# Bidirectional row LSTM with projection, residual, channel selection and masked depthwise bottleneck

A Trainium2 kernel in raw Bass, and a series of changes to it. Each change is traced through the code, then its result is given.

`build` runs the kernel as a chain of phases, each with its own `Block` of engine programs that order one another through counted semaphores. `recurrence` steps an LSTM over the 96 image rows in both directions and stores its states to `h_rows`; `projection` loads them back through four `h_in` buffers, multiplies by `wp` into PSUM and keeps `y` and its statistics. `residual` normalises `y`, adds the input through six `x_in` buffers, and writes a thresholded mask into a view of `stats`, which four sync DMAs store to `mask_rows` and count in `masks_stored`. `selection` and `gather` pick the channels and pack their weights into `wt`. `bottleneck` clears its buffers on gpsimd, reads the masks back, and adds the masked products to the output, once or twice according to `passes`.

## The inputs

The reference program's inputs, by name, type and shape:

~~~text
x: float32 [8, 48, 96, 96]
L0_conv_w_f: float32 [192, 96, 3, 3]
L0_conv_b_f: float32 [192]
L0_conv_w_b: float32 [192, 96, 3, 3]
L0_conv_b_b: float32 [192]
L0_conv_w_proj: float32 [48, 96]
L0_conv_gamma: float32 [48]
L0_conv_beta: float32 [48]
L1_conv_w_pw1: float32 [288, 48]
L1_conv_bn1_g: float32 [288]
L1_conv_bn1_b: float32 [288]
L1_conv_bn1_m: float32 [288]
L1_conv_bn1_v: float32 [288]
L1_conv_w_dw: float32 [288, 1, 3, 3]
L1_conv_bnd_g: float32 [288]
L1_conv_bnd_b: float32 [288]
L1_conv_bnd_m: float32 [288]
L1_conv_bnd_v: float32 [288]
L1_conv_w_pw2: float32 [48, 288]
L1_conv_bn2_g: float32 [48]
L1_conv_bn2_b: float32 [48]
L1_conv_bn2_m: float32 [48]
L1_conv_bn2_v: float32 [48]
L1_conv_w_mask: float32 [1, 48]
L1_conv_b_mask: float32 [1]
L1_conv_w_sal: float32 [288, 48]
L1_conv_b_sal: float32 [288]
~~~

## The kernel

This version passes the check below. Parts that the changes do not touch are left out, as marked.

~~~python
from contextlib import ExitStack
import numpy as np
import concourse.bass as bass
from concourse import mybir
F32 = mybir.dt.float32
F32R = mybir.dt.float32r
I32 = mybir.dt.int32
BF16 = mybir.dt.bfloat16
ACT = mybir.ActivationFunctionType
ALU = mybir.AluOpType
AX = mybir.AxisListType
B, C, H, W = 8, 48, 96, 96
HB = B // 2
HC = 48
HID = 288
P = 128
LO, HI = 0, 64
PX = H * W
NH = HB * W
WP = W + 2
HG = 96
NG = HID // HG
TOPK = 144
EPS = 1e-5
S1, T1, TAP, SD, TD, W2, NPAR = 0, 1, 2, 11, 12, 13, 64
UNITS = 3
UC = 64
CH = 8
CPX = CH * W
NCH = H // CH
X1_PART = 16 * W
CONSTS = 3 * P + HG + 2 * UNITS * UC
ROW_B = B
P_IMAGES = (0, 4, 1, 5)
D_UNITS = (ROW_B, 2, 6, 3, 7)
D_IMAGES = D_UNITS[1:]
GROUPS = (0, 2, 1, 3)
W_A = 0
W_B = W_A + HB * P
W_DG = W_B + HB * 32
# ... lines 41 to 43 left out
W_PRM = W_B2 + 2 * P
W_PRF = W_PRM + 13 * (B + 1)
W_PRB = W_PRF + 4 * len(P_IMAGES)
W_ZT = W_PRB + 4
WCOLS = W_ZT + 1
# ... lines 49 to 51 left out
def recurrence(nc, x_steps, w_gates, w_kinds, h_rows):
    STEPS = H
    SETS = 8
    FULL = B * WP
    XC = 16
    XR = C - XC
    KEEP = 40.0
    with ExitStack() as ctx:
        def sb(name, shape, dt=F32):
            return ctx.enter_context(nc.sbuf_tensor(name, shape, dt))
        def sem(name):
            return ctx.enter_context(nc.semaphore(name))
# ... lines 64 to 79 left out
        gates = [[ctx.enter_context(nc.psum_tensor(f"gates{p}{d}", [P, 2, 512], F32)) for d in range(2)] for p in range(2)]
# ... lines 81 to 101 left out
        block = ctx.enter_context(nc.Block())
        def turns(eng, body):
            body(0, True, False)
            with eng.Fori(1, STEPS // 2 - 1) as i:
                body(i, False, False)
            body(STEPS // 2 - 1, False, True)
        def load_weights(eng, d):
# ... lines 109 to 113 left out
            even, last = 48 + 2 * XC, 112
            eng.dma_start(w_raw[base:base + HC, 0:3], src(0, 1, HC, 0, each)).then_inc(w_loaded[d], 16)
            eng.dma_start(w_raw[base + HC:base + HI, 0:3], src(48, 2, XC, 0, each)).then_inc(w_loaded[d], 16)
            for n in range(2):
                eng.dma_start(w_raw[base + n:base + 32:2, 3:6], src(even, 2, 16, 0, each)).then_inc(w_loaded[d], 16)
# ... lines 119 to 126 left out
        def _(sp):
# ... lines 128 to 132 left out
            def load_next(t, e):
                for d in range(2):
                    sp.dma_start(sig_o[e][HI * d + HC:HI * d + HI], x_steps[t, HI * d:HI * d + XC]).then_inc(next_in[e], 16)
            def shift(e):
                high = [x_both[e][HI * d:HI * d + HI:2].bitcast(F32).rearrange("p b w -> p (b w)") for d in range(2)]
# ... lines 138 to 144 left out
            def store_h(i, e):
                for d in range(2):
                    two = i if d == 0 else i * -1 + (H // 2 - 1)
                    sp.dma_start(h_rows[two, HC * d:HC * d + HC, e if d == 0 else 1 - e],
                                 h_new[e][HI * d:HI * d + HC]).then_inc(h_stored[e], 16)
            load_raw(0, 0)
            sp.wait_ge(dve_clear, 1)
# ... lines 152 to 154 left out
            for d in range(2):
                sp.dma_start(h_new[1][HI * d + HC:HI * d + HI], x_steps[0, HI * d:HI * d + XC]).then_inc(first_in, 16)
            sp.wait_ge(w_clear, 1)
            load_weights(sp, 0)
# ... lines 159 to 167 left out
            for e in range(2):
                sp.wait_ge(x_ready, e + 1)
                shift(e)
                load_raw(2 + e, e)
            def body(i, first=False, raw=True, last=False):
                for e in range(2):
                    t = 2 * i + e
                    if not (first and e == 0):
                        if not (last and e == 1):
                            sp.wait_ge(x_ready, t + 2)
                            shift(1 - e)
                        sp.wait_ge(h_ready, 2 * t)
                        store_h(i - 1 + e, 1 - e)
                        if not last:
                            load_next(t + 2, 1 - e)
                        if raw or (not last and e == 0):
                            load_raw(t + 3, 1 - e)
# ... lines 185 to 194 left out
        def _(pe):
            pe.wait_ge(w_high_ready, 1)
            pe.wait_ge(w_low_ready, 2)
            pe.wait_ge(ones_ready, 2)
            def product(p, d, m, w, n, moving, start=False, stop=False):
                own = slice(HI * d, HI * d + HI)
                return nc.tensor.matmul(gates[p][d][:, m, 0:NH], w[own, n, m, :], moving[own], start=start, stop=stop)
            def body(i, first, last):
                for e in range(2):
                    for p in range(2):
# ... lines 205 to 239 left out
        def _(act):
            act.wait_ge(w_clear, 1)
            load_weights(act, 1)
            for d in range(2):
                act.wait_ge(w_loaded[d], 176)
            nc.scalar.activation(w_high[:], w_raw[:], ACT.Copy).then_inc(w_high_ready, 1)
            act.wait_ge(pool_clear, 4)
            def gate(out, p, d, m, col, func):
                at = slice(HI * d, HI * d + HC)
                return nc.scalar.activation(out[at], gates[p][d][col:col + HC, m, 0:NH].rearrange("p (b w) -> p b w", b=HB), func)
            def body(i, first, last):
                for e in range(2):
                    for p in range(2):
                        q = 4 * i + 2 * e + p
                        for d in range(2):
                            act.wait_ge(if_summed[d], q + 1)
                            gate(sig_f[p], p, d, 0, HI, ACT.Sigmoid).then_inc(sf_ready, 1)
                        for d in range(2):
                            gate(sig_i[p], p, d, 0, 0, ACT.Sigmoid)
                        for d in range(2):
                            act.wait_ge(go_summed[d], q + 1)
                            gate(tanh_g[p], p, d, 1, 0, ACT.Tanh).then_inc(tg_ready, 1)
                        for d in range(2):
                            o = gate(sig_o[e][:, halves(p)], p, d, 1, HI, ACT.Sigmoid)
                        o.then_inc(so_ready, 1)
                        act.wait_ge(cell_ready, q + 1)
                        nc.scalar.activation(tanh_c[p][:], cell[p][:], ACT.Tanh).then_inc(tc_ready, 1)
            turns(act, body)
        @block.vector
        def _(dve):
# ... lines 270 to 281 left out
            def finish_x(u, e):
                dve.wait_ge(x_cast, u + 1)
                nc.vector.scalar_tensor_tensor(x_both[e][:, :, 1:1 + W], x_both[e][:, :, 1:1 + W].bitcast(F32), minus[:, 0:1],
                                               x_raw[e][:], ALU.mult, ALU.add).then_inc(x_ready, 1)
            def split(q, e, p):
                b = halves(p)
# ... lines 288 to 298 left out
            dve.wait_ge(kinds_loaded, 64)
            nc.vector.tensor_scalar(w_part[:], w_high[:, 7].bitcast(F32), kinds[:, 1:2], None, ALU.mult).then_inc(w_part_ready, 1)
            nc.vector.tensor_tensor(w_low[:, 0:7], w_raw[:, 0:7], w_high[:, 0:7].bitcast(F32), ALU.subtract).then_inc(w_low_ready, 1)
            dve.wait_ge(w_part_ready, 1)
            nc.vector.scalar_tensor_tensor(w_low[:, 7], w_raw[:, 7], kinds[:, 0:1], w_part[:], ALU.mult, ALU.add).then_inc(w_low_ready, 1)
            cast_x(1, 1, 32)
            finish_x(1, 1)
            dve.wait_ge(pool_clear, 4)
            dve.wait_ge(cell_clear, 6)
            def body(i, first, last):
                for e in range(2):
                    for p in range(2):
                        t = 2 * i + e
                        q = 2 * t + p
                        if p == 0 and not (first and e == 0) and not (last and e == 1):
                            finish_x(t + 1, 1 - e)
                        dve.wait_ge(sf_ready, 2 * q + 2)
                        if not (first and e == 0):
                            dve.wait_ge(cell_ready, q - 1)
                        nc.vector.tensor_tensor(f_c[p][:], sig_f[p][:], cell[p][:], ALU.mult).then_inc(fc_ready, 1)
                        if p == 1 and not last:
                            cast_x(t + 2, e, 32 * (i + 2))
                        dve.wait_ge(tg_ready, 2 * q + 2)
                        nc.vector.tensor_tensor(i_g[p][:], sig_i[p][:], tanh_g[p][:], ALU.mult).then_inc(ig_ready, 1)
                        dve.wait_ge(fc_ready, q + 1)
                        dve.wait_ge(ig_ready, q + 1)
                        nc.vector.tensor_tensor(cell[p][:], f_c[p][:], i_g[p][:], ALU.add).then_inc(cell_ready, 1)
                        dve.wait_ge(tc_ready, q + 1)
                        dve.wait_ge(so_ready, q + 1)
                        if p == 0:
                            if not (last and e == 1):
                                dve.wait_ge(next_in[e], 32 * (i + 1))
                            at_least(dve, h_stored[e], 32 * i)
                        nc.vector.tensor_tensor(h_new[e][:, halves(p)], sig_o[e][:, halves(p)], tanh_c[p][:],
                                                ALU.mult).then_inc(h_ready, 1)
                        dve.wait_ge(h_ready, q + 1)
                        if not (last and e == 1):
                            split(q, e, p)
            turns(dve, body)
        @block.gpsimd
        def _(pool):
            for e in range(2):
                for d in range(2):
                    ones = nc.gpsimd.memset(x_last[e][HI * d + XR:HI * d + HI].bitcast(F32), 1.0)
                ones.then_inc(ones_ready, 1)
            pool.wait_ge(ones_ready, 2)
            for p in range(2):
                nc.gpsimd.memset(cell[p][:], 0.0).then_inc(cell_clear, 1)
            pool.wait_ge(cell_clear, 2)
            for d in range(2):
                rest = slice(HI * d + HC - 16, HI * d + HI)
                for p in range(2):
                    nc.gpsimd.memset(sig_i[p][rest], 0.0)
                    nc.gpsimd.memset(tanh_g[p][rest], 0.0)
                    nc.gpsimd.memset(sig_f[p][rest], 1.0)
                    nc.gpsimd.memset(cell[p][rest], KEEP).then_inc(pool_clear, 1)
            pool.wait_ge(pool_clear, 4)
            for d in range(2):
                for p in range(2):
                    nc.gpsimd.memset(cell[p][HI * d + HC - 16:HI * d + HC], 0.0).then_inc(cell_clear, 1)
def projection(nc, h_rows, w_proj, y, stats):
    ROWS, BUFS = 2, 4
    TURN = ROWS * BUFS
    with ExitStack() as ctx:
        def sem(name):
            return ctx.enter_context(nc.semaphore(name))
        wp = ctx.enter_context(nc.sbuf_tensor("wp", [P, 64], F32))
        h_in = [ctx.enter_context(nc.sbuf_tensor(f"h_in{n}", [P, ROWS, B, W], F32)) for n in range(BUFS)]
        ps = ctx.enter_context(nc.psum_tensor("proj", [P, TURN, 512], F32))
        wp_loaded, gaps_zero = sem("wp_loaded"), sem("gaps_zero")
        h_loaded = [sem(f"h_loaded{n}") for n in range(BUFS)]
        row_summed, row_kept, row_measured = sem("row_summed"), sem("row_kept"), sem("row_measured")
        block = ctx.enter_context(nc.Block())
        @block.sync
        def _(sp):
            sp.wait_ge(gaps_zero, 1)
            for d in range(2):
                sp.dma_start(wp[HC * d:HC * d + HC], w_proj[HI * d:HI * d + HC]).then_inc(wp_loaded, 16)
            def body(i, first):
                for n in range(BUFS):
                    if first:
                        sp.wait_ge(gaps_zero, n + 2)
                    r = TURN * i + ROWS * n
                    at_least(sp, row_summed, r - TURN + ROWS)
                    sp.dma_start(h_in[n][0:2 * HC], h_rows[BUFS * i + n]).then_inc(h_loaded[n], 16)
            body(0, True)
            with sp.Fori(1, H // TURN) as i:
                body(i, False)
        @block.tensor
        def _(pe):
            pe.wait_ge(wp_loaded, 32)
            def body(i, first):
                for k in range(TURN):
                    if k % ROWS == 0:
                        pe.wait_ge(h_loaded[k // ROWS], 16 * i + 16)
                    at_least(pe, row_kept, TURN * (i - 1) + k + 1)
                    for half in range(2):
                        mm = nc.tensor.matmul(ps[64 * half:64 * half + 64, k, 0:NH], wp[:],
                                              h_in[k // ROWS][:, k % ROWS, HB * half:HB * half + HB, :],
                                              start=True, stop=True)
                    mm.then_inc(row_summed, 1)
            body(0, True)
            with pe.Fori(1, H // TURN) as i:
                body(i, False)
        @block.scalar
        def _(act):
            with act.Fori(0, H // TURN) as i:
                for k in range(TURN):
                    act.wait_ge(row_summed, TURN * i + k + 1)
                    nc.scalar.activation(y[:, :, bass.ds(TURN * i + k, 1), :],
                                         ps[:, k, 0:NH].rearrange("p (b r w) -> p b r w", b=HB, r=1),
                                         ACT.Identity).then_inc(row_kept, 1)
        @block.vector
        def _(dve):
            nc.vector.memset(wp[96:128], 0.0).then_inc(gaps_zero, 1)
            for n in range(BUFS):
                nc.vector.memset(h_in[n][96:128], 0.0).then_inc(gaps_zero, 1)
            with dve.Fori(0, H // TURN) as i:
                for k in range(TURN):
                    dve.wait_ge(row_kept, TURN * i + k + 1)
                    nc.vector.bn_stats(stats[:, bass.ds((TURN * i + k) * 6, 6)],
                                       y[:, :, bass.ds(TURN * i + k, 1), :]).then_inc(row_measured, 1)
            dve.wait_ge(row_measured, H)
def residual(nc, y, stats, consts, norms, x_lanes, sums, folded, prefetch, w_mask, b_mask, mask_rows, masks_stored):
    PART = X1_PART
    PARTS = HB * PX // PART
    BUFS = 6
    AHEAD = 3
    BLOCK = 512
    BLOCKS = PX // BLOCK
    with ExitStack() as ctx:
        def sb(name, shape, dt=F32):
            return ctx.enter_context(nc.sbuf_tensor(name, shape, dt))
        def sem(name):
            return ctx.enter_context(nc.semaphore(name))
        pairing = sb("pairing", [P, P])
        nv = sb("nv", [P, 4, 8])
        half_stat = sb("half_stat", [P, 2])
        moments = sb("moments", [P, 2])
        root = sb("root", [P, 8])
        ratio = sb("ratio", [P, 8])
        tmp = sb("tmp", [P, 8])
        w_one = sb("w_one", [P, 63])
        limit = sb("limit", [P, 2])
        x_in = [sb(f"x_in{n}", [P, PART]) for n in range(BUFS)]
        masks = stats[:, 0:BLOCK].bitcast(BF16).rearrange("p (h x) -> p h x", h=2)
        part_sums = sb("part_sums", [P, PARTS])
        ps = ctx.enter_context(nc.psum_tensor("moment_ps", [P, 2], F32))
        logits = ctx.enter_context(nc.psum_tensor("logits", [P, 2, BLOCK], F32))
        one_clear, mask_loaded, limit_ready, logits_done, masks_ready = (
            sem(n) for n in ("one_clear", "mask_loaded", "limit_ready", "logits_done", "masks_ready"))
        pairing_loaded, nv_loaded, x_gaps = sem("pairing_loaded"), sem("nv_loaded"), sem("x_gaps")
        x_loaded = [[sem(f"x2_loaded{half}{n}") for n in range(BUFS)] for half in range(2)]
        step, averaged, rooted, relued, added = (sem(n) for n in ("step", "averaged", "rooted", "relued", "added"))
        block = ctx.enter_context(nc.Block())
        def load(eng, half, i):
            n = i % BUFS
            at = i % HB * PX + i // HB * PART
            eng.dma_start(x_in[n][64 * half:64 * half + C], x_lanes[half, :, at:at + PART]).then_inc(x_loaded[half][n], 16)
        def own(i):
            return y[:, i % HB].rearrange("p r w -> p (r w)")[:, i // HB * PART:(i // HB + 1) * PART]
        @block.sync
        def _(sp):
            sp.dma_start(pairing[:], consts[:, 0:P]).then_inc(pairing_loaded, 16)
            sp.dma_start(nv[:], norms).then_inc(nv_loaded, 16)
            sp.wait_ge(one_clear, 1)
            for half in range(2):
                lanes = slice(64 * half, 64 * half + 64)
                sp.dma_start(w_one[lanes, 31:32], w_mask[lanes, 64 * half:64 * half + 1],
                             allow_slow_non_contiguous=True).then_inc(mask_loaded, 16)
            sp.dma_start(limit[:, 0:1], b_mask).then_inc(mask_loaded, 16)
            for i in range(PARTS):
                if i < BUFS:
                    sp.wait_ge(x_gaps, i + 1)
                else:
                    sp.wait_ge(added, i - BUFS + 1)
                load(sp, 0, i)
            prefetch(sp)
            sp.wait_ge(masks_ready, 1)
            for pair in range(HB):
                sp.dma_start(mask_rows[:, pair].rearrange("h (j x) -> j h x", x=BLOCK),
                             masks[32 * pair:32 * pair + BLOCKS]).then_inc(masks_stored, 16)
        @block.tensor
        def _(pe):
            pe.wait_ge(pairing_loaded, 16)
            pe.wait_ge(step, 3)
            nc.tensor.matmul(ps[:], pairing[:], moments[:], start=True, stop=True).then_inc(averaged, 1)
            pe.wait_ge(mask_loaded, 48)
            for j in range(BLOCKS):
                if j % 3 == 0:
                    pe.wait_ge(added, HB * (j // 3 + 1))
                for pair in range(HB):
                    for half in range(2):
                        lanes = slice(64 * half, 64 * half + 64)
                        mm = nc.tensor.matmul(logits[32 * pair:32 * pair + 32, half, :], w_one[lanes, 31 - j:63 - j],
                                              y[lanes, pair].rearrange("p r w -> p (r w)")[:, BLOCK * j:BLOCK * (j + 1)],
                                              start=(j == 0), stop=(j == BLOCKS - 1), skip_group_check=True)
            mm.then_inc(logits_done, 1)
        @block.scalar
        def _(act):
            for i in range(AHEAD):
                act.wait_ge(x_gaps, i + 1)
                load(act, 1, i)
            act.wait_ge(step, 6)
            nc.scalar.activation(root[:], tmp[:], ACT.Sqrt).then_inc(rooted, 1)
            act.wait_ge(step, 13)
            for i in range(PARTS):
                if i + AHEAD < PARTS:
                    if i + AHEAD < BUFS:
                        act.wait_ge(x_gaps, i + AHEAD + 1)
                    else:
                        act.wait_ge(added, i + AHEAD - BUFS + 1)
                    load(act, 1, i + AHEAD)
                at = own(i)
                nc.scalar.activation(at, at, ACT.Relu, bias=folded[:, 1, 7:8],
                                     scale=folded[:, 0, 7:8]).then_inc(relued, 1)
        @block.vector
        def _(dve):
            for n in range(BUFS):
                nc.vector.memset(x_in[n][:], 0.0).then_inc(x_gaps, 1)
            count = [0]
            def then(ins):
                count[0] += 1
                ins.then_inc(step, 1)
                dve.wait_ge(step, count[0])
            then(nc.vector.bn_aggr(half_stat[:], stats[:]))
            then(nc.vector.tensor_copy(moments[:, 0:1], half_stat[:, 0:1]))
            then(nc.vector.scalar_tensor_tensor(moments[:, 1:2], half_stat[:, 0:1], half_stat[:, 0:1],
                                                half_stat[:, 1:2], ALU.mult, ALU.add))
            dve.wait_ge(averaged, 1)
            dve.wait_ge(nv_loaded, 16)
            then(nc.vector.tensor_copy(half_stat[:], ps[:]))
            nc.vector.tensor_copy(nv[:, 3, 7:8], half_stat[:, 0:1]).then_inc(x_gaps, 1)
            dve.wait_ge(x_gaps, BUFS + 1)
            nc.vector.tensor_scalar(ratio[:, 0:1], half_stat[:, 0:1], half_stat[:, 0:1], -1.0, ALU.mult,
                                    ALU.mult).then_inc(x_gaps, 1)
            dve.wait_ge(x_gaps, BUFS + 2)
            then(nc.vector.tensor_tensor(nv[:, 0, 7:8], ratio[:, 0:1], half_stat[:, 1:2], ALU.add))
            then(nc.vector.tensor_scalar(tmp[:], nv[:, 0, :], EPS, None, ALU.add))
            dve.wait_ge(rooted, 1)
            then(nc.vector.reciprocal(ratio[:], root[:]))
            then(nc.vector.tensor_tensor(ratio[:], ratio[:], tmp[:], ALU.mult))
            then(nc.vector.tensor_tensor(ratio[:], ratio[:], root[:], ALU.add))
            then(nc.vector.tensor_scalar(root[:], ratio[:], 0.5, None, ALU.mult))
            then(nc.vector.reciprocal(ratio[:], root[:]))
            then(nc.vector.tensor_tensor(folded[:, 0, :], ratio[:], nv[:, 1, :], ALU.mult))
            nc.vector.tensor_tensor(tmp[:], folded[:, 0, :], nv[:, 3, :], ALU.mult).then_inc(x_gaps, 1)
            dve.wait_ge(x_gaps, BUFS + 3)
            then(nc.vector.tensor_tensor(folded[:, 1, :], nv[:, 2, :], tmp[:], ALU.subtract))
            dve.wait_ge(mask_loaded, 48)
            nc.vector.tensor_scalar(limit[:, 1:2], limit[:, 0:1], -1.0, None, ALU.mult).then_inc(limit_ready, 1)
            for i in range(PARTS):
                dve.wait_ge(relued, i + 1)
                for half in range(2):
                    dve.wait_ge(x_loaded[half][i % BUFS], 16 * (i // BUFS) + 16)
                at = own(i)
                nc.vector.scalar_tensor_tensor(at, at, 1.0, x_in[i % BUFS][:], ALU.mult, ALU.add,
                                               accum_out=part_sums[:, i:i + 1]).then_inc(added, 1)
            dve.wait_ge(added, PARTS)
            then(nc.vector.tensor_reduce(sums[:], part_sums[:].rearrange("p (n b) -> p b n", b=HB), AX.X, ALU.add))
            dve.wait_ge(limit_ready, 1)
            dve.wait_ge(logits_done, 1)
            nc.vector.tensor_scalar(masks, logits[:], limit[:, 1:2], None, ALU.is_ge).then_inc(masks_ready, 1)
        @block.gpsimd
        def _(pool):
            nc.gpsimd.memset(w_one[:], 0.0).then_inc(one_clear, 1)
def selection(nc, sums, folded, cst, ws, bs, par, loaded, place, passes, y, out_lanes, copied):
    with ExitStack() as ctx:
        def sb(name, shape, dt=F32):
            return ctx.enter_context(nc.sbuf_tensor(name, shape, dt))
        def sem(name):
            return ctx.enter_context(nc.semaphore(name))
        ident, ones = cst[:, P:2 * P], cst[:, 2 * P:3 * P]
        before = cst[:, 3 * P:3 * P + HG]
        sal = sb("sal", [HG, NG, B])
        spread = [sb(f"spread{n}", [HG, NG, HG]) for n in range(2)]
        above = sb("above", [HG, NG, B])
        chosen = sb("chosen", [HG, NG, B])
# ... lines 577 to 579 left out
        ps_s = ctx.enter_context(nc.psum_tensor("ps_s", [P, NG, B], F32))
        ps_b = [ctx.enter_context(nc.psum_tensor(f"ps_b{n}", [P, 512], F32)) for n in range(2)]
        ps_p = ctx.enter_context(nc.psum_tensor("ps_p", [P, NG, B], F32))
        ps_z = ctx.enter_context(nc.psum_tensor("ps_z", [P, C], F32))
        ps_t = ctx.enter_context(nc.psum_tensor("ps_t", [P, B], F32))
# ... lines 585 to 590 left out
        def _(sp):
            for pair in range(HB):
                sp.dma_start(out_lanes[:, pair * PX:(pair + 1) * PX],
                             y[0:HI + C, pair].rearrange("p r w -> p (r w)")).then_inc(copied, 16)
        @block.vector
        def _(dve):
# ... lines 597 to 601 left out
            dve.wait_ge(loaded, 80)
            nc.vector.tensor_scalar(scales[:], ident[0:C, 0:C], folded[0:C, 0, 6:7], None, ALU.mult).then_inc(scales_ready, 1)
            for g in range(NG):
                do(nc.vector.tensor_copy(par[:, g, S1:T1 + 1], folded[0:HG, :, g]), False)
                do(nc.vector.tensor_copy(par[:, g, SD:TD + 1], folded[0:HG, :, NG + g]), False)
            dve.wait_ge(act_did, NG)
            def spread_out(b):
                for g in range(NG):
                    do(nc.vector.tensor_scalar(spread[b % 2][:, g, :], ident[0:HG, 0:HG], sal[:, g, b:b + 1], None,
                                               ALU.mult), False)
                marks["spread", b] = d[0]
# ... lines 613 to 631 left out
            for g in range(NG):
                nc.vector.tensor_tensor(par[:, g, W2:W2 + C], par[:, g, W2:W2 + C], ps_z[0:HG], ALU.mult).then_inc(w2_scaled, 1)
            dve.wait_ge(w2_scaled, NG)
            do(nc.vector.tensor_scalar(passes[0:1, 0:1], most[0:1], float(TOPK), 1.0, ALU.is_gt, ALU.add))
        @block.scalar
        def _(act):
            act.wait_ge(pe_did, 1)
            for g in range(NG):
                nc.scalar.activation(sal[:, g, :], ps_s[0:HG, g, :], ACT.Sigmoid, bias=bs[:, g:g + 1],
                                     scale=1.0 / PX).then_inc(act_did, 1)
        @block.tensor
        def _(pe):
            def did(mm, name):
                mm.then_inc(pe_did, 1)
                t[0] += 1
                assert t[0] == marks_pe(*name), name
            pe.wait_ge(loaded, 80)
            for g in range(NG):
                for half in range(2):
                    mm = nc.tensor.matmul(ps_s[0:HG, g, HB * half:HB * half + HB], ws[:, half, g, :], sums[:],
                                          start=(g == 0 and half == 0), stop=(g == NG - 1 and half == 1),
                                          skip_group_check=True)
            did(mm, ("sal", 0))
            pe.wait_ge(scales_ready, 1)
            nc.tensor.matmul(ps_z[0:HG, :], ones[0:C, 0:HG], scales[:], start=True, stop=True).then_inc(scales_spread, 1)
            for b in range(B):
                pe.wait_ge(dve_did, marks["spread", b])
                if b >= 2:
                    pe.wait_ge(dve_did, marks["counted", b - 2])
                did(nc.tensor.matmul(ps_b[b % 2][0:HG, 0:HID], ones[0:HG, 0:HG], spread[b % 2][:], start=True, stop=True),
                    ("spread", b))
            pe.wait_ge(dve_did, marks["chosen"])
            first = True
            for g in range(NG):
                for k in range(g + 1):
                    nc.tensor.matmul(ps_p[0:HG, g, :], (before if k == g else ones)[0:HG, 0:HG], chosen[:, k, :],
                                     start=first, stop=(g == NG - 1 and k == g), skip_group_check=True)
                    first = False
            for g in range(NG):
                mm = nc.tensor.matmul(ps_t[0:HG, :], ones[0:HG, 0:HG], chosen[:, g, :], start=(g == 0), stop=(g == NG - 1))
            did(mm, ("places", 0))
# ... lines 673 to 679 left out
def gather(nc, q, cst, par, w1, place, folded, wt, packs, packs_stored, passes):
    with ExitStack() as ctx:
        def sb(name, shape, dt=F32):
            return ctx.enter_context(nc.sbuf_tensor(f"{name}{q}", shape, dt))
        def sem(name):
            return ctx.enter_context(nc.semaphore(f"{name}_{q}"))
# ... lines 686 to 693 left out
        ps_w = [ctx.enter_context(nc.psum_tensor(f"ps_w{q}{n}", [P, 512], F32)) for n in range(2)]
        ps_q = [ctx.enter_context(nc.psum_tensor(f"ps_q{q}{n}", [P, 512], F32)) for n in range(2)]
        ps_b = ctx.enter_context(nc.psum_tensor(f"ps_tail{q}", [P, 512], F32))
# ... lines 697 to 708 left out
        def _(sp):
            def program():
                if q == 1:
                    sp.wait_ge(cleared, 1)
                    sp.wait_ge(w1_copied, B)
                    sp.wait_ge(diagonal, len(P_IMAGES))
                    sp.wait_ge(last_copied, 1)
                    sp.dma_start(packs, wt[:]).then_inc(packs_stored, 16)
            guarded(sp, program)
        @block.gpsimd
        def _(pool):
            def program():
                nc.gpsimd.memset(wt[:, W_B:W_B + HB * 32], 0.0)
                nc.gpsimd.memset(wt[:, W_P2:W_PRM], 0.0).then_inc(cleared, 1)
            guarded(pool, program)
        @block.tensor
        def _(pe):
            def program():
                for b in range(B):
                    n, half = b % 2, b // HB
                    pe.wait_ge(onehot_ready, b + 1)
                    if b >= 2:
                        pe.wait_ge(copied, b - 1)
                        pe.wait_ge(w1_copied, b - 1)
                    for g in range(NG):
                        nc.tensor.matmul(ps_w[n][64 * half:64 * half + 64, 0:P], w1[:, g, :], onehot[n][:, g, :],
                                         start=(g == 0), stop=(g == NG - 1), skip_group_check=True)
                    for g in range(NG):
                        nc.tensor.matmul(ps_w[n][64 * half:64 * half + 64, P:TOPK], w1[:, g, :],
                                         onehot_b[:, g, b % HB, half, :],
                                         start=(g == 0), stop=(g == NG - 1), skip_group_check=True)
                    if b in P_IMAGES:
                        for i in range(2):
                            for m in range(2):
                                for g in range(NG):
                                    nc.tensor.matmul(ps_q[n][64 * m:64 * m + 64, NPAR * (i + 1):NPAR * (i + 2)],
                                                     onehot[n][:, g, 64 * i:64 * i + 64], par[:, g, :],
                                                     start=(g == 0), stop=(g == NG - 1), skip_group_check=True)
                    for g in range(NG):
                        mm = nc.tensor.matmul(ps_q[n][:, 0:NPAR], onehot[n][:, g, :], par[:, g, :],
                                              start=(g == 0), stop=(g == NG - 1), skip_group_check=True)
                    mm.then_inc(gathered, 1)
                for turn in range(2):
                    for i in range(HB):
                        lane = 32 * ((i + 2 * turn) % HB)
                        for g in range(NG):
                            mm = nc.tensor.matmul(ps_b[lane:lane + 32, NPAR * turn:NPAR * (turn + 1)],
                                                  onehot_b[:, g, i, :, :], par[:, g, :],
                                                  start=(g == 0), stop=(g == NG - 1), skip_group_check=True)
                mm.then_inc(gathered, 1)
            guarded(pe, program)
        @block.scalar
        def _(act):
            def program():
                act.wait_ge(cleared, 1)
                for b in range(B):
                    n, half, pair = b % 2, b // HB, b % HB
                    own = slice(64 * half, 64 * half + 64)
                    act.wait_ge(gathered, b + 1)
                    nc.scalar.activation(wt[own, W_A + P * pair:W_A + P * (pair + 1)], ps_w[n][own, 0:P], ACT.Copy)
                    to = W_B + 32 * pair + 16 * half
                    nc.scalar.activation(wt[own, to:to + 16], ps_w[n][own, P:TOPK], ACT.Copy).then_inc(w1_copied, 1)
            guarded(act, program)
# ... lines 772 to 833 left out
def bottleneck(nc, y, out_lanes, wt, packs, passes, copied, mask_rows, masks_stored):
    NP, ND, NZ = len(P_IMAGES), len(D_UNITS), len(GROUPS)
    JOBS = 9
    with ExitStack() as ctx:
        def sb(name, shape, dt=F32):
            return ctx.enter_context(nc.sbuf_tensor(name, shape, dt))
        def sem(name):
            return ctx.enter_context(nc.semaphore(name))
# ... lines 842 to 849 left out
        ps1 = ctx.enter_context(nc.psum_tensor("ps1", [P, 4, 512], F32))
        psd = ctx.enter_context(nc.psum_tensor("psd", [P, 2, 512], F32))
        ps2 = ctx.enter_context(nc.psum_tensor("ps2", [P, 2, 512], F32))
# ... lines 853 to 867 left out
        def span(c, r):
            first, last = CH * c - 1 + 5 * r, CH * c + 4 + 5 * r
            lo, hi = max(first, 0), min(last, H)
            return lo, hi, 5 * r + lo - first
        def job(c, slot, r=0):
            return 3 + JOBS * c + 2 * slot + r
# ... lines 874 to 877 left out
        ALL_JOBS = job(NCH - 1, 4)
        ALL_D, ALL_P, ALL_Z = ND * NCH, NP * NCH, NZ * NCH
        def h1_of(b, c):
            if b in P_IMAGES:
                return h1p[P_IMAGES.index(b) % 2]
            return h1d[(ND * c + D_UNITS.index(b)) % 2]
        def over_passes(eng, one_pass):
            n = eng.value_load(passes[0:1, 0:1], min_val=1, max_val=2)
            one_pass(0)
            with eng.If(n > 1):
                one_pass(1)
        block = ctx.enter_context(nc.Block())
        @block.sync
        def _(sp):
            sp.sem_inc(w_in, 16)
            sp.wait_ge(borders, 7)
            def masks(o):
                for n in range(ALL_Z):
                    c, g = divmod(n, NZ)
                    sp.wait_ge(zm_done, ALL_Z * o + max(n - 1, 0) + 1)
                    for half in range(2):
                        a = mask_rows[half, GROUPS[g], c * CPX:(c + 1) * CPX]
                        every = bass.AP(tensor=a.tensor, offset=a.offset, ap=[[0, C], [1, CPX]])
                        sp.dma_start(mask[n % 2][64 * half:64 * half + C], every).then_inc(mask_in[n % 2], 16)
            masks(0)
            npass = sp.value_load(passes[0:1, 0:1], min_val=1, max_val=2)
            with sp.If(npass > 1):
                for added in out_added:
                    sp.wait_ge(added, 16 * (ALL_Z // 2))
                sp.dma_start(wt[:], packs).then_inc(w_in, 16)
                masks(1)
                sp.wait_ge(w_in, 32)
        @block.tensor
        def _(pe):
            def one_pass(o):
                J, D, PU, Z = ALL_JOBS * o, ALL_D * o, ALL_P * o, ALL_Z * o
# ... lines 914 to 1017 left out
        def _(act):
# ... lines 1019 to 1023 left out
            def one_pass(o):
                J, D, PU, Z = ALL_JOBS * o, ALL_D * o, ALL_P * o, ALL_Z * o
# ... lines 1026 to 1133 left out
        def _(dve):
            dve.sem_inc(acc_done, 1)
            dve.sem_inc(zm_done, 1)
            def one_pass(o):
                D, Z = ALL_D * o, ALL_Z * o
                TAPS = 8
                def add_taps(c, s, these):
# ... lines 1141 to 1143 left out
                    for tap in these:
                        if tap > 1:
                            dve.wait_ge(chain, (TAPS - 1) * (D + d) + tap - 1)
                        a = rows(acc[d % 4][:])
                        nc.vector.scalar_tensor_tensor(a, window(h1d[d % 2], tap), par(D_UNITS[s], TAP + tap), a, ALU.mult,
                                                       ALU.add).then_inc(acc_done if tap == TAPS else chain, 1)
                def masked(c, g):
# ... lines 1151 to 1155 left out
                    nc.vector.scalar_tensor_tensor(zm, ps2[:, :, 0:NH], wt[:, W_ZT:W_ZT + 1], m, ALU.add,
                                                   ALU.mult).then_inc(zm_done, 1)
                FIRST, SECOND = (1, 2, 3, 4), (5, 6, 7, 8)
                dve.wait_ge(w_in, 16 * o + 16)
# ... lines 1160 to 1165 left out
                    if c:
                        masked(c - 1, 3)
                    add_taps(c, 1, SECOND)
                    add_taps(c, 2, FIRST + SECOND)
                    add_taps(c, 3, FIRST)
                    masked(c, 0)
                    add_taps(c, 3, SECOND)
                    add_taps(c, 4, FIRST)
                    masked(c, 1)
                    add_taps(c, 4, SECOND)
                for g in (2, 3):
                    masked(NCH - 1, g)
            over_passes(dve, one_pass)
        @block.gpsimd
        def _(pool):
            pool.wait_ge(masks_stored, 16 * HB)
            nc.gpsimd.memset(zeros[:], 0.0).then_inc(borders, 1)
            for n, buf in enumerate(h1p + h1d):
                pool.wait_ge(borders, n + 1)
                nc.gpsimd.memset(buf[:], 0.0).then_inc(borders, 1)
            for n, buf in enumerate(mask):
                nc.gpsimd.memset(buf[:], 0.0).then_inc(borders, 1)
            pool.wait_ge(copied, 16 * HB)
            def one_pass(o):
                Z = ALL_Z * o
                for n in range(ALL_Z):
                    c, g = divmod(n, NZ)
                    at = GROUPS[g] * PX + c * CPX
                    pool.wait_ge(zm_done, Z + n + 2)
                    pool.dma_start(out_lanes[:, at:at + CPX], z[n % 2][0:HI + C],
                                   accum_op=ALU.add).then_inc(out_added[n % 2], 16)
                for added in out_added:
                    pool.wait_ge(added, 16 * (ALL_Z // 2) * (o + 1))
            over_passes(pool, one_pass)
def build(nc, x_steps, x_lanes, w_gates, w_kinds, w_proj, norms, consts, w_sal, b_sal, hid, w_pw1, w_mask, b_mask, out):
    h_rows = nc.dram_tensor("h_rows", [H // 2, 2 * HC, 2, B, W], F32).ap()
    packs = nc.dram_tensor("packs", [P, WCOLS], F32).ap()
    mask_rows = nc.dram_tensor("mask_rows", [2, HB, PX], BF16).ap()
    recurrence(nc, x_steps, w_gates, w_kinds, h_rows)
    with ExitStack() as ctx:
        def sb(name, shape, dt=F32):
            return ctx.enter_context(nc.sbuf_tensor(name, shape, dt))
# ... lines 1208 to 1210 left out
        packs_stored = ctx.enter_context(nc.semaphore("packs_stored"))
        copied = ctx.enter_context(nc.semaphore("x1_copied"))
        masks_stored = ctx.enter_context(nc.semaphore("masks_stored"))
        y = sb("y", [P, HB, H, W])
        wt = sb("wt", [P, WCOLS])
        with ExitStack() as own:
            stats = own.enter_context(nc.sbuf_tensor("stats", [P, 6 * H], F32))
            projection(nc, h_rows, w_proj, y, stats)
            cst = own.enter_context(nc.sbuf_tensor("cst", [P, CONSTS], F32))
            par = own.enter_context(nc.sbuf_tensor("par", [HG, NG, NPAR], F32))
            w1 = own.enter_context(nc.sbuf_tensor("w1", [HG, NG, 64], F32))
            place = own.enter_context(nc.sbuf_tensor("place", [HG, NG, B], F32))
            ws = own.enter_context(nc.sbuf_tensor("ws", [P, 2, NG, HG], F32))
            bs = own.enter_context(nc.sbuf_tensor("bs", [HG, NG], F32))
            loaded = own.enter_context(nc.semaphore("selection_loaded"))
            def prefetch(sp):
                for to, src in ((cst, consts), (ws, w_sal), (bs, b_sal), (par, hid), (w1, w_pw1)):
                    sp.dma_start(to[:], src).then_inc(loaded, 16)
            residual(nc, y, stats, consts, norms, x_lanes, sums, folded, prefetch, w_mask, b_mask, mask_rows,
                     masks_stored)
            selection(nc, sums, folded, cst, ws, bs, par, loaded, place, passes, y, out, copied)
            for q in (1, 0):
                gather(nc, q, cst, par, w1, place, folded, wt, packs, packs_stored, passes)
        bottleneck(nc, y, out, wt, packs, passes, copied, mask_rows, masks_stored)
def kernel(x, L0_conv_w_f, L0_conv_b_f, L0_conv_w_b, L0_conv_b_b, L0_conv_w_proj, L0_conv_gamma, L0_conv_beta,
# ... lines 1236 to 1323 left out
    args = [nc.dram_tensor(name, a.shape, mybir.dt.from_np(a.dtype), kind="ExternalInput").ap() for name, a in ins.items()]
    args.append(nc.dram_tensor("out", (HI + C, HB * PX), F32, kind="ExternalOutput").ap())
# ... lines 1326 to 1330 left out
~~~

## The check

Each version is built for the chip and then run in the instruction-level simulator with its race detector on. The run must end, and the outputs must be finite and agree with the reference within bounds. A version can fail by a data race (a PSUM bank conflict among them), a semaphore race, a deadlock, NaN or inf, wrong values, a read of memory that it has not written, or a refusal by the build. The simulator fills memory that was never written with NaN and refuses most reads of bytes that still belong to an earlier tile.

## Change 1, to the kernel above

~~~diff
--- before.py
+++ after.py
@@ -362,28 +362,25 @@
     with ExitStack() as ctx:
         def sem(name):
             return ctx.enter_context(nc.semaphore(name))
-        wp = ctx.enter_context(nc.sbuf_tensor("wp", [P, 64], F32))
-        h_in = [ctx.enter_context(nc.sbuf_tensor(f"h_in{n}", [P, ROWS, B, W], F32)) for n in range(BUFS)]
+        wp = ctx.enter_context(nc.sbuf_tensor("wp", [2 * HC, 64], F32))
+        h_in = [ctx.enter_context(nc.sbuf_tensor(f"h_in{n}", [2 * HC, ROWS, B, W], F32)) for n in range(BUFS)]
         ps = ctx.enter_context(nc.psum_tensor("proj", [P, TURN, 512], F32))
-        wp_loaded, gaps_zero = sem("wp_loaded"), sem("gaps_zero")
+        wp_loaded = sem("wp_loaded")
         h_loaded = [sem(f"h_loaded{n}") for n in range(BUFS)]
         row_summed, row_kept, row_measured = sem("row_summed"), sem("row_kept"), sem("row_measured")
         block = ctx.enter_context(nc.Block())
         @block.sync
         def _(sp):
-            sp.wait_ge(gaps_zero, 1)
             for d in range(2):
                 sp.dma_start(wp[HC * d:HC * d + HC], w_proj[HI * d:HI * d + HC]).then_inc(wp_loaded, 16)
-            def body(i, first):
+            def body(i):
                 for n in range(BUFS):
-                    if first:
-                        sp.wait_ge(gaps_zero, n + 2)
                     r = TURN * i + ROWS * n
                     at_least(sp, row_summed, r - TURN + ROWS)
-                    sp.dma_start(h_in[n][0:2 * HC], h_rows[BUFS * i + n]).then_inc(h_loaded[n], 16)
-            body(0, True)
+                    sp.dma_start(h_in[n][:], h_rows[BUFS * i + n]).then_inc(h_loaded[n], 16)
+            body(0)
             with sp.Fori(1, H // TURN) as i:
-                body(i, False)
+                body(i)
         @block.tensor
         def _(pe):
             pe.wait_ge(wp_loaded, 32)
@@ -410,9 +407,6 @@
                                          ACT.Identity).then_inc(row_kept, 1)
         @block.vector
         def _(dve):
-            nc.vector.memset(wp[96:128], 0.0).then_inc(gaps_zero, 1)
-            for n in range(BUFS):
-                nc.vector.memset(h_in[n][96:128], 0.0).then_inc(gaps_zero, 1)
             with dve.Fori(0, H // TURN) as i:
                 for k in range(TURN):
                     dve.wait_ge(row_kept, TURN * i + k + 1)
~~~

The change allocates `wp` and `h_in` with `2 * HC` partitions in place of `P`, and removes the memsets of the unused partitions together with `gaps_zero` and its waits. Two things are to be checked: whether the DMAs write every partition of `wp` and `h_in` that the matmuls into `ps` now contract over, and whether the first loads are ordered after all earlier uses of their bytes without `gaps_zero`.

`wp` is filled by two DMAs, `wp[HC * d:HC * d + HC]` for d = 0 and 1: partitions 0 to 47 and 48 to 95, all 96 it has. One entry of `h_rows` has `2 * HC` = 96 rows of 2 × 8 × 96 values, and `h_in[n][:]` takes it whole. Both matmul operands span those 96 partitions, behind `wp_loaded` at 32 and `h_loaded` at `16 * i + 16`. Every contracted row is written; the 32 dropped rows held zeros.

`gaps_zero` was raised by five vector memsets with no wait before them, on partitions 96 to 127. Engine work of `recurrence` ends with its `Block`, the same boundary behind which `selection` reads `sums` with only `loaded` awaited.

For DMAs, loading `h_rows[0]` needs the last `store_h`, since `two` is 0 at i = 47. The vector's waits on `h_stored` stop at `32 * i` = 1504, before that store counts. Its order never came through `gaps_zero`, and the change leaves it standing.

Verdict: it passes the check.

Result: the version passed the check.

## Change 2, on top of change 1

~~~diff
--- before.py
+++ after.py
@@ -885,6 +885,7 @@
         def _(sp):
             sp.sem_inc(w_in, 16)
             sp.wait_ge(borders, 7)
+            sp.wait_ge(masks_stored, 16 * HB)
             def masks(o):
                 for n in range(ALL_Z):
                     c, g = divmod(n, NZ)
@@ -1172,7 +1173,6 @@
             over_passes(dve, one_pass)
         @block.gpsimd
         def _(pool):
-            pool.wait_ge(masks_stored, 16 * HB)
             nc.gpsimd.memset(zeros[:], 0.0).then_inc(borders, 1)
             for n, buf in enumerate(h1p + h1d):
                 pool.wait_ge(borders, n + 1)
~~~

The change moves the wait for `masks_stored` in `bottleneck` from the start of the gpsimd program to the sync program, after its wait on `borders`. Two things are to be checked: whether the reads of `mask_rows` in `masks(0)` come after its stores, and whether the DMAs out of `masks` in `stats` have finished before the gpsimd memsets write any bytes that `stats` held.

Four sync DMAs in `residual` store `masks[32 * pair:32 * pair + BLOCKS]`, and each adds 16 to `masks_stored`. The sync program of `bottleneck` now awaits `16 * HB` = 64 before `masks(0)` issues its first read of `mask_rows`. Those reads follow the stores.

The same DMAs read `stats`. That tensor belongs to `own` in `build`, which closes before `bottleneck` allocates, and the buffers that `bottleneck` then allocates, `mask` among them, can take bytes it held. The gpsimd program now opens with the memset of `zeros` and goes through `h1p`, `h1d` and `mask` with waits on `borders` alone. Sync reaches its new wait only past `sp.wait_ge(borders, 7)`, and 7 = 1 + 2 + 2 + 2 counts all of those memsets, so the wait comes after everything it would have to hold back.

`selection` and `gather` take no `masks_stored` parameter. By the Trainium skill, "DMA: Bandwidth & Descriptors", only the full completion count shows that a DMA is done. The memset of a `mask` buffer in those bytes is unordered against the DMA's read of `stats`.

Verdict: it fails with a data race.

Result: the version failed with a data race.

~~~text
RaceCondition: Single-core race (core 0)
WRITE(mask0) without proper synchronization with prior op READ(stats) that updates masks_stored to 16, but this WRITE only waited on masks_stored >= 0. The prior op is SDMA packets on HWDGE queue of SP (qSPDynamicHW) engines 0,1,2,3,4,5,6,7,8 (#1060 on engine 0).
Prior Instruction I-2014 :  SP DMACopy wait:S[masks_ready]>=1 out=[dt.bfloat16@mask_rows_set:[[512, 18], [36864, 2], [1, 512]]] in=[dt.bfloat16@stats_set:[[1152, 18], [512, 2], [1, 512]]] queue=qSPDynamicHW mode=Copy oob_is_err=True cce_op=AluOpType.bypass single_packet=False ant_dge_precooked=True  update:S[masks_stored]+=16
Current Instruction I-13564 :  PL Memset out=[dt.bfloat16@mask0_set:[[768, 128], [1, 768]]] mode=Const constant=0  update:S[borders]++1
~~~

## Change 3, on top of change 1

~~~diff
--- before.py
+++ after.py
@@ -435,7 +435,7 @@
         w_one = sb("w_one", [P, 63])
         limit = sb("limit", [P, 2])
         x_in = [sb(f"x_in{n}", [P, PART]) for n in range(BUFS)]
-        masks = stats[:, 0:BLOCK].bitcast(BF16).rearrange("p (h x) -> p h x", h=2)
+        masks = x_in[0][:, 0:BLOCK].bitcast(BF16).rearrange("p (h x) -> p h x", h=2)
         part_sums = sb("part_sums", [P, PARTS])
         ps = ctx.enter_context(nc.psum_tensor("moment_ps", [P, 2], F32))
         logits = ctx.enter_context(nc.psum_tensor("logits", [P, 2, BLOCK], F32))
~~~

The change places the `masks` view in the first `BLOCK` columns of `x_in[0]` instead of those of `stats`. Two things are to be checked: whether every load into `x_in[0]` and every add that reads it is done before `masks` is written, and whether the bytes of `x_in[0]` stay unwritten after `residual` returns until the DMAs to `mask_rows` have read them.

`PARTS` is 24 and `BUFS` is 6, so `x_in[0]` serves i = 0, 6, 12 and 18. The add for i = 18 awaits 16 * 3 + 16 = 64 on `x_loaded[half][0]` for both halves, which is all four loads of each. `dve.wait_ge(added, PARTS)` then awaits all 24 adds before `masks` is written. The first place is ordered.

`x_in` lives in the `ExitStack` of `residual`, whose sync program ends by issuing the four DMAs counted in `masks_stored`. Ahead of `x_in[0]`, from `pairing` to `limit`, lie 253 floats per partition. `selection` allocates from the same point: `sal` has floats 0 to 23 and `spread[0]` floats 24 to 311, so its group g = 2, from 216, reaches into `x_in[0]`.

`spread_out(0)` writes that group after `loaded` and `act_did`. `loaded` counts the five prefetch DMAs, issued before the mask DMAs, and `selection` takes no `masks_stored`. The vector write to `spread[0]` can meet a DMA still reading `x_in[0]`.

Verdict: it fails with a data race.

Result: the version failed with a data race.

~~~text
RaceCondition: Single-core race (core 0)
WRITE(spread0) without proper synchronization with prior op READ(x_in0) that updates masks_stored to 16, but this WRITE only waited on masks_stored >= 0. The prior op is SDMA packets on HWDGE queue of SP (qSPDynamicHW) engines 0,1,2,3,4,5,6,7,8 (#1060 on engine 0).
Prior Instruction I-2014 :  SP DMACopy wait:S[masks_ready]>=1 out=[dt.bfloat16@mask_rows_set:[[512, 18], [36864, 2], [1, 512]]] in=[dt.bfloat16@x_in0_set:[[3072, 18], [512, 2], [1, 512]]] queue=qSPDynamicHW mode=Copy oob_is_err=True cce_op=AluOpType.bypass single_packet=False ant_dge_precooked=True  update:S[masks_stored]+=16
[cut]
~~~

## Change 4, to the kernel above

~~~diff
--- before.py
+++ after.py
@@ -441,7 +441,7 @@
         w_one = sb("w_one", [P, 63])
         limit = sb("limit", [P, 2])
         x_in = [sb(f"x_in{n}", [P, PART]) for n in range(BUFS)]
-        masks = stats[:, 0:BLOCK].bitcast(BF16).rearrange("p (h x) -> p h x", h=2)
+        masks = x_in[0][:, 0:BLOCK].bitcast(BF16).rearrange("p (h x) -> p h x", h=2)
         part_sums = sb("part_sums", [P, PARTS])
         ps = ctx.enter_context(nc.psum_tensor("moment_ps", [P, 2], F32))
         logits = ctx.enter_context(nc.psum_tensor("logits", [P, 2, BLOCK], F32))
~~~

The change makes `masks` a view of the first `BLOCK` columns of `x_in[0]` where it was a view of `stats`. Two things are to be checked: whether no byte of `x_in[0]` is written by `selection` or later code before the DMAs counted by `masks_stored` have read it, and whether the last add reading `x_in[0]` is complete before the `tensor_scalar` writes `masks`.

`x_in` is entered in the `ExitStack` of `residual` and is released when `residual` returns. The sync program there ends with four DMAs that read `masks` and add 16 each to `masks_stored`; `selection`, called next, has no such parameter. Counting floats per partition, 253 are allocated ahead of `x_in[0]`, from `pairing` to `limit`. `selection` starts from the same point with `sal` in 0 to 23 and `spread[0]` in 24 to 311. Group g = 2 of `spread[0]`, floats 216 to 311, therefore covers the start of `x_in[0]`.

The vector engine writes that group in `spread_out(0)`, behind `loaded` at 80 and `act_did`. The 80 comes from the five prefetch DMAs, issued before the mask DMAs, and tells nothing of the later reads. The bytes are not protected.

At the second place, `x_in[0]` is read by the adds i = 0, 6, 12 and 18, and `dve.wait_ge(added, PARTS)` awaits all 24 before `masks` is written. That holds, but the write to `spread[0]` still races with the DMA reading `x_in[0]`.

Verdict: it fails with a data race.

Result: the version failed with a data race.

~~~text
RaceCondition: Single-core race (core 0)
WRITE(spread0) without proper synchronization with prior op READ(x_in0) that updates masks_stored to 16, but this WRITE only waited on masks_stored >= 0. The prior op is SDMA packets on HWDGE queue of SP (qSPDynamicHW) engines 0,1,2,3,4,5,6,7,8 (#1060 on engine 0).
Prior Instruction I-2024 :  SP DMACopy wait:S[masks_ready]>=1 out=[dt.bfloat16@mask_rows_set:[[512, 18], [36864, 2], [1, 512]]] in=[dt.bfloat16@x_in0_set:[[3072, 18], [512, 2], [1, 512]]] queue=qSPDynamicHW mode=Copy oob_is_err=True cce_op=AluOpType.bypass single_packet=False ant_dge_precooked=True  update:S[masks_stored]+=16
[cut]
~~~
